# A change to a kernel

A Trainium2 kernel in raw Bass. Each change is traced through the code before it is run; then its result is given, and at the end why.

## The inputs

From the reference program:

~~~python
kernel_name = 'mk_flamingo_gated_d1_seqx_r8_5c7a4e'
~~~

The reference program's inputs, by name, type and shape:

~~~text
x: float32 [4, 256, 256]
ctx_512: float32 [4, 256, 64]
g_xattn: float32 [1]
g_ffn: float32 [1]
L0_xattn_Wq: float32 [64, 64]
L0_xattn_Wk: float32 [64, 64]
L0_xattn_gamma_raw: float32 []
L0_ffn_gate_w: float32 [8, 256]
L0_ffn_w_gate: float32 [8, 256, 176]
L0_ffn_w_up: float32 [8, 256, 176]
L0_ffn_w_down: float32 [8, 176, 256]
L0_ffn_sw_gate: float32 [256, 704]
L0_ffn_sw_up: float32 [256, 704]
L0_ffn_sw_down: float32 [704, 256]
L0_ffn_shared_gate_w: float32 [256, 1]
~~~

## The kernel

This version passes the check below.

~~~python
from contextlib import ExitStack
import concourse.bass as bass
from concourse import mybir
ALU = mybir.AluOpType
ACT = mybir.ActivationFunctionType
F32 = mybir.dt.float32
F32R = mybir.dt.float32r
U32 = mybir.dt.uint32
P = 128
NB, NTOK, D, DC = 4, 256, 256, 64
KD = D // P
E, EI, SI = 8, 176, 704
MOE_CH = E * EI // P
CHUNKS = (E * EI + SI) // P
SH_CH = CHUNKS - MOE_CH
TAIL = E * EI + SI - CHUNKS * P
PAIRS = CHUNKS // 2
SLOTS = PAIRS + 1
TOPK = int(NTOK * 0.3)
ROUNDS = (TOPK + 7) // 8
EPS = 1e-5
CW = 10
TOPK_DONE = [1, 2, 4, 6, 8, ROUNDS]
C_SLOT = SH_CH // 2
C_SLOTS = PAIRS - C_SLOT
BIG = 3.0e38
assert 2 * PAIRS == CHUNKS and TAIL == 64 and NTOK == 2 * P
PIECE = 1024
PIECES = []
for _q in range(CHUNKS // 4):
    PIECES += [("gu", 4 * _q), ("gu", 4 * _q + 2), ("wd", 4 * _q)]
PIECES += [("tail", CHUNKS)]
C_IOTA, C_HALF, C_SCAL, C_GW = P, P + 8, P + 9, P + 12
CONST = C_GW + KD * CW
WCOLS = PIECE * (len(PIECES) - 1) + 512
RING = 5
EARLY = 7
WARM_LOAD, WARM_COPY, WARM_TOPK, WARM_Y = 7, 3, 7, 12
def gu_at(chunk):
    n = PIECES.index(("tail", CHUNKS) if chunk == CHUNKS else ("gu", chunk - chunk % 2))
    return n, n * PIECE + (0 if chunk == CHUNKS else 512 * (chunk % 2))
def wd_at(chunk):
    n = PIECES.index(("tail", CHUNKS) if chunk == CHUNKS else ("wd", chunk - chunk % 4))
    return n, n * PIECE + (256 if chunk == CHUNKS else 256 * (chunk % 4))
def is_expert(chunk):
    return SH_CH <= chunk < CHUNKS
def build(nc, x, qk_in, const, wpack, out):
    x_v = x.rearrange("b (r p) d -> p (b r) d", p=P)
    out_v = out.rearrange("b (r p) d -> p (b r) d", p=P)
    NSLOT = NB * SLOTS
    with ExitStack() as ctx:
        def sb(name, shape, dt=F32):
            return ctx.enter_context(nc.sbuf_tensor(name, shape, dt))
        def sem(name):
            return ctx.enter_context(nc.semaphore(name))
        def bank(name):
            return ctx.enter_context(nc.psum_tensor(name, [P, 512], F32))
        gate_ps = [bank("gate0"), bank("gate1")]
        up_ps = [bank("up0"), bank("up1")]
        sim_ps = bank("sim_ps")
        down_ps = [bank("down0"), bank("down1")]
        misc_ps = bank("misc")
        c_ps = sim_ps
        xs = sb("xs", [P, 2 * NB, D])
        qk_sb = sb("qk_sb", [DC, 2 * DC + NB * NTOK])
        w_qk = qk_sb[:, 0:2 * DC]
        ctxT = qk_sb[:, 2 * DC:]
        qT = sb("qT", [DC, NB * NTOK])
        kT = sb("kT", [DC, NB * NTOK])
        const_sb = sb("const_sb", [P, CONST])
        ident = const_sb[:, 0:P]
        iota8 = const_sb[:, C_IOTA:C_IOTA + 8]
        minus_half = const_sb[:, C_HALF:C_HALF + 1]
        scal_sb = const_sb[:, C_SCAL:C_SCAL + 3]
        gw_raw = const_sb[:, C_GW:C_GW + KD * CW]
        idle = sb("idle", [P, 512], mybir.dt.bfloat16)
        tscal = sb("tscal", [P, 3])
        coef = sb("coef", [P, 4])
        c_res, c_adj, c_ffn = coef[:, 1:2], coef[:, 2:3], tscal[:, 1:2]
        gw = sb("gw", [P, KD, 2 * CW], F32R)
        shared_w = sb("shared_w", [P, NB, 2])
        raw = sb("raw", [P, RING, PIECE])
        w_hi = sb("w_hi", [P, WCOLS], F32R)
        w_lo = sb("w_lo", [P, WCOLS], F32R)
        sim = sb("sim", [P, NB, 2, NTOK])
        work = sb("work", [P, 2, NTOK])
        top8 = sb("top8", [P, 2, 8])
        th1 = sb("th1", [P, 2, NTOK])
        adj = sb("adj", [P, 2, NTOK])
        st1 = sb("st1", [P, 2, 6])
        mv1 = sb("mv1", [P, NB, 2, 2])
        ln1 = sb("ln1", [P, NB, 4, 2])
        st2 = sb("st2", [P, 2, 6])
        mv2 = sb("mv2", [P, 2, 2])
        rs2 = sb("rs2", [P, 2, 2])
        y = sb("y", [P, 2, D])
        yT_hi = sb("yT_hi", [P, NB, 2 * NTOK], F32R)
        yT_lo = sb("yT_lo", [P, NB, 2 * NTOK], F32R)
        lg = sb("lg", [P, 2, CW])
        lmax = sb("lmax", [P, 2, 8])
        lidx = sb("lidx", [P, 2, 8], U32)
        lidf = sb("lidf", [P, 2, 2])
        dz = sb("dz", [P, 2, 2])
        tdz = sb("tdz", [P, 2, 2])
        wts = sb("wts", [P, 2, 3])
        pick = sb("pick", [P, 2, 2, E])
        comb = sb("comb", [P, 2, E])
        cT = sb("cT", [E, NTOK])
        c_sb = sb("c_sb", [P, 2, NTOK])
        act_in = sb("act_in", [P, 1])
        act_out = sb("act_out", [P, 1])
        silu_sb = sb("silu_sb", [P, 2, 512])
        h32 = sb("h32", [P, 2, 512])
        h_hi = sb("h_hi", [P, 3, 512], F32R)
        h_lo = sb("h_lo", [P, 3, 512], F32R)
        qk0_in, ctx_in, const_in = (sem(n) for n in ("qk0_in", "ctx_in", "const_in"))
        c_in = sem("c_in")
        x_in = [sem(f"x_in{b}") for b in range(NB)]
        raw_in = [sem(f"raw_in{s}") for s in range(RING)]
        out_sent = sem("out_sent")
        qk_ready, sim_ready, adjT_ready, yT_ready, logit_ready, cT_ready = (sem(n) for n in (
            "qk_ready", "sim_ready", "adjT_ready", "yT_ready", "logit_ready", "cT_ready"))
        gu_ready, down_done = sem("gu_ready"), sem("down_done")
        tscal_done, q_copied, sim_copied, tanh_done, th1_done, base_done = (sem(n) for n in (
            "tscal_done", "q_copied", "sim_copied", "tanh_done", "th1_done", "base_done"))
        yhi_done, tdz_done, cT_copied, silu_done, hhi_done, whi_done = (sem(n) for n in (
            "yhi_done", "tdz_done", "cT_copied", "silu_done", "hhi_done", "whi_done"))
        zeroed, xstat_step, mv1_done, topk_step, adj_done, x2a_done, x2_done = (sem(n) for n in (
            "zeroed", "xstat_step", "mv1_done", "topk_step", "adj_done", "x2a_done", "x2_done"))
        stat2_step, mv2_done, y_done, ylo_done, route_step, dz_done, comb_done = (sem(n) for n in (
            "stat2_step", "mv2_done", "y_done", "ylo_done", "route_step", "dz_done", "comb_done"))
        t2_done, hid_done, moe_added, out_done, k_copied, shared_done = (sem(n) for n in (
            "t2_done", "hid_done", "moe_added", "out_done", "k_copied", "shared_done"))
        lg_copied, tail_lo_done = sem("lg_copied"), sem("tail_lo_done")
        gw_split, coef_step, ln1_step, ln1_done = (sem(n) for n in (
            "gw_split", "coef_step", "ln1_step", "ln1_done"))
        rs2_step, rs2_done, wlo_done, hlo_done = (sem(n) for n in (
            "rs2_step", "rs2_done", "wlo_done", "hlo_done"))
        def later_sim_bank(b):
            return {1: sim_ps, 2: down_ps[0], 3: up_ps[1]}[b]
        def sim_bank(b, r):
            if b == 0:
                return (misc_ps, down_ps[1])[r][:, 0:NTOK]
            return later_sim_bank(b)[:, r * NTOK:(r + 1) * NTOK]
        def batches_of_sim(b):
            return b + 2
        def yT_bank(b, k):
            return down_ps[0][:, 0:NTOK] if b == 0 and k == 1 else misc_ps[:, k * NTOK:(k + 1) * NTOK]
        def halves_of_y(b, k):
            return 1 + k if b == 0 else b + 2
        def qk_bank(b):
            return (up_ps[1], gate_ps[0], gate_ps[1], up_ps[0])[b]
        def hidden_made(eng, s):
            if C_SLOT <= s % SLOTS < PAIRS:
                eng.wait_ge(hid_done, s // SLOTS * C_SLOTS + s % SLOTS - C_SLOT + 1)
            else:
                eng.wait_ge(t2_done, s + 1)
        def low_made(eng, s):
            if s % SLOTS == PAIRS:
                eng.wait_ge(tail_lo_done, s // SLOTS + 1)
            else:
                eng.wait_ge(hlo_done, s // SLOTS * PAIRS + s % SLOTS + 1)
        block = ctx.enter_context(nc.Block())
        @block.sync
        def _(sp):
            def spread_c(b):
                sp.wait_ge(cT_copied, b + 1)
                if b >= 2:
                    sp.wait_ge(hid_done, C_SLOTS * (b - 1))
                sp.dma_start(c_sb[:, b % 2, :], cT[:, None, :].to_broadcast([E, P // E, NTOK])).then_inc(c_in, 16)
            first = 2 * DC + NTOK
            sp.dma_start(qk_sb[:, 0:first], qk_in[:, 0:first]).then_inc(qk0_in, 16)
            sp.dma_start(xs[:, 0:2, :], x_v[:, 0:2, :]).then_inc(x_in[0], 16)
            for n in range(len(PIECES)):
                if n == len(PIECES) - 1:
                    spread_c(0)
                if n >= RING:
                    sp.wait_ge(wlo_done, n - RING + 1)
                w = min(PIECE, WCOLS - n * PIECE)
                sp.dma_start(raw[:, n % RING, 0:w], wpack[:, n * PIECE:n * PIECE + w]).then_inc(raw_in[n % RING], 16)
                if n == 0:
                    sp.dma_start(qk_sb[:, first:], qk_in[:, first:]).then_inc(ctx_in, 16)
                if 1 <= n < NB:
                    b = n
                    sp.dma_start(xs[:, 2 * b:2 * b + 2, :], x_v[:, 2 * b:2 * b + 2, :]).then_inc(x_in[b], 16)
            for b in range(NB):
                if b + 1 < NB:
                    spread_c(b + 1)
                for i in (2 * b, 2 * b + 1):
                    sp.wait_ge(out_done, i + 1)
                    sp.dma_start(out_v[:, i, :], xs[:, i, :]).then_inc(out_sent, 16)
            sp.wait_ge(out_sent, 16 * 2 * NB)
        @block.tensor
        def _(pe):
            def query_key(b, ps):
                pe.matmul(ps[:, 0:NTOK], w_qk, ctxT[:, b * NTOK:(b + 1) * NTOK],
                          start=True, stop=True).then_inc(qk_ready, 1)
            def similarity(b):
                pe.wait_ge(q_copied, b + 1)
                pe.wait_ge(k_copied, b + 1)
                for r in range(2):
                    i = 2 * b + r
                    pe.matmul(sim_bank(b, r), qT[:, i * P:(i + 1) * P], kT[:, b * NTOK:(b + 1) * NTOK],
                              start=True, stop=True).then_inc(sim_ready, 1)
            def transpose_adj(b):
                for c in range(2):
                    pe.wait_ge(adj_done, 2 * b + c + 1)
                    for r in range(2):
                        last = pe.transpose(misc_ps[:, r * NTOK + c * P:r * NTOK + (c + 1) * P],
                                            adj[:, c, r * P:(r + 1) * P], ident)
                last.then_inc(adjT_ready, 1)
            def transpose_y(b):
                for r in range(2):
                    pe.wait_ge(y_done, 2 * b + r + 1)
                    for k in range(KD):
                        half = pe.transpose(yT_bank(b, k)[:, r * P:(r + 1) * P], y[:, r, k * P:(k + 1) * P], ident)
                        if r == 1:
                            half.then_inc(yT_ready, 1)
            def logits(b):
                pe.wait_ge(yhi_done, halves_of_y(b, 1))
                pe.wait_ge(ylo_done, halves_of_y(b, 1))
                pe.wait_ge(gw_split, 2)
                for r in range(2):
                    for k in range(KD):
                        at = slice(k * NTOK + r * P, k * NTOK + (r + 1) * P)
                        base = r * 2 * CW
                        pe.matmul(misc_ps[:, base:base + 2 * CW], yT_hi[:, b, at], gw[:, k, :],
                                  start=(k == 0), stop=False, skip_group_check=True)
                        last = pe.matmul(misc_ps[:, base:base + CW], yT_lo[:, b, at], gw[:, k, 0:CW],
                                         start=False, stop=(k == KD - 1), skip_group_check=True)
                last.then_inc(logit_ready, 1)
            def transpose_comb(b):
                pe.wait_ge(comb_done, b + 1)
                for r in range(2):
                    last = pe.transpose(misc_ps[0:E, r * P:(r + 1) * P], comb[:, r, :], ident)
                last.then_inc(cT_ready, 1)
            def gate_up(s, between=None):
                g, m = s // SLOTS, s % SLOTS
                if s >= 2:
                    pe.wait_ge(silu_done, s - 1)
                    pe.wait_ge(t2_done, s - 1)
                chunks = (2 * m, 2 * m + 1) if m < PAIRS else (CHUNKS,)
                for q, c in enumerate(chunks):
                    n, col = gu_at(c)
                    if g == 0:
                        pe.wait_ge(whi_done, n + 1)
                        pe.wait_ge(wlo_done, n + 1)
                    banks = (gate_ps, up_ps) if m < PAIRS else (gate_ps,)
                    for y_part, made, parts in ((yT_hi, yhi_done, (w_hi, w_lo)), (yT_lo, ylo_done, (w_hi,))):
                        for half, dst in enumerate(banks):
                            for k in range(KD):
                                if m == 0 and q == 0 and half == 0:
                                    pe.wait_ge(made, halves_of_y(g, k))
                                wk = slice(col + (half * KD + k) * P, col + (half * KD + k + 1) * P)
                                for w in parts:
                                    last = pe.matmul(dst[s % 2][:, q * NTOK:(q + 1) * NTOK], w[:, wk],
                                                     y_part[:, g, k * NTOK:(k + 1) * NTOK],
                                                     start=(y_part is yT_hi and k == 0 and w is w_hi),
                                                     stop=(y_part is yT_lo and k == KD - 1))
                    if q == 0 and between is not None:
                        between()
                last.then_inc(gu_ready, 1)
            def down(s):
                g, m = s // SLOTS, s % SLOTS
                pe.wait_ge(hhi_done, s + 1)
                if m == 0 and g >= 1:
                    pe.wait_ge(out_done, 2 * g)
                if m == C_SLOT and g >= 1:
                    pe.wait_ge(moe_added, g)
                chunks = (2 * m, 2 * m + 1)
                if g == 0:
                    piece = wd_at(chunks[-1] if m < PAIRS else CHUNKS)[0]
                    pe.wait_ge(whi_done, piece + 1)
                    pe.wait_ge(wlo_done, piece + 1)
                if m == PAIRS:
                    col = wd_at(CHUNKS)[1]
                    for n, (rows, w) in enumerate(((slice(P - TAIL, P), w_lo), (slice(0, P), w_hi))):
                        if n == 1:
                            low_made(pe, s)
                        for r in range(2):
                            last = pe.matmul(down_ps[1][:, r * D:(r + 1) * D], h_hi[rows, s % 3, r * P:(r + 1) * P],
                                             w[rows, col:col + D], start=False, stop=(n == 1), skip_group_check=True)
                    last.then_inc(down_done, 1)
                    return
                for h, parts in ((h_hi, (w_hi, w_lo)), (h_lo, (w_hi,))):
                    if h is h_lo:
                        low_made(pe, s)
                    for q, c in enumerate(chunks):
                        wc = slice(wd_at(c)[1], wd_at(c)[1] + D)
                        for r in range(2):
                            for w in parts:
                                last = pe.matmul(down_ps[0 if is_expert(c) else 1][:, r * D:(r + 1) * D],
                                                 h[:, s % 3, q * NTOK + r * P:q * NTOK + (r + 1) * P], w[:, wc],
                                                 start=(c in (0, SH_CH) and r == 0 and h is h_hi and w is w_hi),
                                                 stop=(c == CHUNKS - 1 and h is h_lo),
                                                 skip_group_check=True)
                last.then_inc(down_done, 1)
            def keep_warm(n):
                for _ in range(n):
                    pe.matmul(gate_ps[0][:, :], idle[:, 0:P], idle[:, :], start=True, stop=True)
            pe.wait_ge(zeroed, 1)
            keep_warm(WARM_LOAD)
            pe.wait_ge(qk0_in, 16)
            query_key(0, qk_bank(0))
            keep_warm(WARM_COPY)
            similarity(0)
            pe.wait_ge(ctx_in, 16)
            for b in range(1, NB):
                query_key(b, qk_bank(b))
            for b in range(1, NB):
                similarity(b)
            pe.wait_ge(topk_step, 4 * (ROUNDS - 4))
            keep_warm(WARM_TOPK)
            pe.wait_ge(const_in, 16)
            transpose_adj(0)
            keep_warm(WARM_Y)
            pe.wait_ge(x2_done, 1)
            transpose_y(0)
            pe.wait_ge(sim_copied, batches_of_sim(NB - 1))
            for s in range(NSLOT):
                g, m = s // SLOTS, s % SLOTS
                gate_up(s, between={0: lambda: logits(g), 1: lambda: transpose_comb(g)}.get(m))
                if m == 8 and g + 1 < NB:
                    transpose_y(g + 1)
                if s >= 2:
                    down(s - 2)
                if m == 6 and g + 1 < NB:
                    pe.wait_ge(cT_copied, g + 1)
                    transpose_adj(g + 1)
            down(NSLOT - 2)
            down(NSLOT - 1)
        @block.scalar
        def _(act):
            def weights_hi(n):
                w = min(PIECE, WCOLS - n * PIECE)
                act.wait_ge(raw_in[n % RING], 16 * (n // RING + 1))
                act.activation(w_hi[:, n * PIECE:n * PIECE + w], raw[:, n % RING, 0:w], ACT.Copy).then_inc(whi_done, 1)
            def copy_q(b):
                act.wait_ge(qk_ready, b + 1)
                act.activation(qT[:, b * NTOK:(b + 1) * NTOK], qk_bank(b)[0:DC, 0:NTOK], ACT.Copy).then_inc(q_copied, 1)
            def copy_k(b):
                act.activation(kT[:, b * NTOK:(b + 1) * NTOK], qk_bank(b)[DC:2 * DC, 0:NTOK], ACT.Copy).then_inc(k_copied, 1)
            def copy_sim(b):
                if b == 0:
                    for r in range(2):
                        act.wait_ge(topk_step, 3 + r)
                        act.activation(sim[:, 0, r, :], sim_bank(0, r), ACT.Copy).then_inc(sim_copied, 1)
                else:
                    act.wait_ge(sim_ready, 2 * b + 2)
                    act.activation(sim[:, b, :, :], later_sim_bank(b)[:, :], ACT.Copy).then_inc(sim_copied, 1)
            def tanh_sim(b):
                act.wait_ge(sim_copied, batches_of_sim(b))
                if b >= 1:
                    act.wait_ge(adj_done, 2 * b)
                act.activation(th1[:, :, :], sim[:, b, :, :], ACT.Tanh, scale=1.0 / 32).then_inc(tanh_done, 1)
                act.wait_ge(tanh_done, b + 1)
                act.activation(th1[:, :, :], th1[:, :, :], ACT.Copy, bias=1.0).then_inc(th1_done, 1)
            def residual_base(b):
                act.wait_ge(ln1_done, b + 1)
                for r in range(2):
                    act.activation(xs[:, 2 * b + r, :], xs[:, 2 * b + r, :], ACT.Identity,
                                   bias=ln1[:, b, 3, r:r + 1], scale=ln1[:, b, 2, r:r + 1]).then_inc(base_done, 1)
            def split_y(b):
                if b == 0:
                    for k in range(KD):
                        act.wait_ge(yT_ready, k + 1)
                        act.activation(yT_hi[:, 0, k * NTOK:(k + 1) * NTOK], yT_bank(0, k), ACT.Copy).then_inc(yhi_done, 1)
                else:
                    act.wait_ge(yT_ready, KD * (b + 1))
                    act.activation(yT_hi[:, b, :], misc_ps[:, :], ACT.Copy).then_inc(yhi_done, 1)
            def copy_cT(b):
                act.wait_ge(cT_ready, b + 1)
                if b >= 1:
                    act.wait_ge(c_in, 16 * b)
                act.activation(cT[:, :], misc_ps[0:E, 0:NTOK], ACT.Copy).then_inc(cT_copied, 1)
            def silu(s):
                act.wait_ge(gu_ready, s + 1)
                if s >= 2:
                    act.wait_ge(t2_done, s - 1)
                if s % SLOTS < PAIRS:
                    act.activation(silu_sb[:, s % 2, :], gate_ps[s % 2][:, :], ACT.Silu).then_inc(silu_done, 1)
                else:
                    act.activation(silu_sb[P - TAIL:P, s % 2, 0:NTOK], gate_ps[s % 2][0:TAIL, 0:NTOK],
                                   ACT.Silu).then_inc(silu_done, 1)
            def hidden_hi(s):
                hidden_made(act, s)
                if s >= 3:
                    act.wait_ge(down_done, s - 2)
                rows, cols = (slice(0, P), 512) if s % SLOTS < PAIRS else (slice(P - TAIL, P), NTOK)
                act.activation(h_hi[rows, s % 3, 0:cols], h32[rows, s % 2, 0:cols], ACT.Copy).then_inc(hhi_done, 1)
            act.wait_ge(zeroed, 2)
            act.activation(act_out[:, :], act_in[:, :], ACT.Silu)
            act.wait_ge(const_in, 16)
            act.activation(tscal[:, 0:2], scal_sb[:, 0:2], ACT.Tanh).then_inc(tscal_done, 1)
            act.activation(tscal[:, 2:3], scal_sb[:, 2:3], ACT.Tanh, scale=0.5).then_inc(tscal_done, 1)
            copy_q(0)
            weights_hi(0)
            copy_sim(0)
            tanh_sim(0)
            for n in range(1, EARLY):
                weights_hi(n)
                if n == 1:
                    for b in range(1, NB):
                        copy_q(b)
                        copy_k(b)
                if n == 2:
                    residual_base(0)
                if 2 <= n <= NB:
                    copy_sim(n - 1)
            split_y(0)
            tanh_sim(1)
            for s in range(NSLOT):
                g, m = s // SLOTS, s % SLOTS
                if m == 0:
                    act.wait_ge(dz_done, g + 1)
                    act.activation(tdz[:, :, :], dz[:, :, :], ACT.Tanh, scale=0.5).then_inc(tdz_done, 1)
                if m == 1:
                    copy_cT(g)
                silu(s)
                if g == 0 and EARLY + m < len(PIECES):
                    weights_hi(EARLY + m)
                if m == 3 and g + 1 < NB:
                    residual_base(g + 1)
                if m == 8 and g + 1 < NB:
                    split_y(g + 1)
                if m == 8 and g + 1 < NB:
                    hidden_hi(s - 1)
                if m != 7 or g + 1 == NB:
                    hidden_hi(s)
                if m == 8 and g + 2 < NB:
                    tanh_sim(g + 2)
        @block.vector
        def _(dve):
            def stats(tile, st, mv, step, done, count):
                for r in range(2):
                    dve.bn_stats(st[:, r, :], tile[:, r, :]).then_inc(step, 1)
                for r in range(2):
                    dve.wait_ge(step, 2 * count + r + 1)
                    dve.bn_aggr(mv[:, r, :], st[:, r, :]).then_inc(done, 1)
            def x_stats(b):
                dve.wait_ge(x_in[b], 16)
                if b >= 1:
                    dve.wait_ge(mv1_done, 2 * b)
                stats(xs[:, 2 * b:2 * b + 2, :], st1, mv1[:, b, :, :], xstat_step, mv1_done, b)
            def topk_rounds(b, first, end):
                def follow(n):
                    if n >= 2:
                        dve.wait_ge(topk_step, n - 1)
                def source(k, r):
                    if k > 0:
                        return work[:, r, :]
                    return sim_bank(0, r) if b == 0 else sim[:, b, r, :]
                for k in range(first, end):
                    n = b * (4 * ROUNDS - 2) + 4 * k
                    for r in range(2):
                        if k == 0:
                            dve.wait_ge(*((sim_ready, r + 1) if b == 0 else (sim_copied, batches_of_sim(b))))
                        follow(n + r)
                        dve.max(top8[:, r, :], source(k, r)).then_inc(topk_step, 1)
                    if k < ROUNDS - 1:
                        for r in range(2):
                            follow(n + 2 + r)
                            dve.match_replace(work[:, r, :], top8[:, r, :], source(k, r),
                                              -BIG).then_inc(topk_step, 1)
            def adjacency(b):
                kth = TOPK - 8 * (ROUNDS - 1) - 1
                dve.wait_ge(th1_done, b + 1)
                if b >= 1:
                    dve.wait_ge(adjT_ready, b)
                for r in range(2):
                    dve.wait_ge(topk_step, (b + 1) * (4 * ROUNDS - 2) - 1 + r)
                    dve.scalar_tensor_tensor(adj[:, r, :], sim[:, b, r, :], top8[:, r, kth:kth + 1], th1[:, r, :],
                                             ALU.is_ge, ALU.mult).then_inc(adj_done, 1)
                dve.wait_ge(adj_done, 2 * (b + 1))
                dve.wait_ge(base_done, 2 * (b + 1))
                xb = xs[:, 2 * b:2 * b + 2, :]
                dve.scalar_tensor_tensor(xb, adj[:, :, :], c_adj, xb, ALU.mult, ALU.add).then_inc(x2a_done, 1)
            def finish_x2(b):
                xb = xs[:, 2 * b:2 * b + 2, :]
                dve.wait_ge(x2a_done, b + 1)
                dve.wait_ge(adjT_ready, b + 1)
                dve.scalar_tensor_tensor(xb, misc_ps[:, :].rearrange("p (r n) -> p r n", r=2), c_adj, xb,
                                         ALU.mult, ALU.add).then_inc(x2_done, 1)
                dve.wait_ge(x2_done, b + 1)
                stats(xb, st2, mv2, stat2_step, mv2_done, b)
            def normalise(b):
                dve.wait_ge(rs2_done, b + 1)
                if b >= 1:
                    dve.wait_ge(yT_ready, KD * b)
                for r in range(2):
                    dve.tensor_scalar(y[:, r, :], xs[:, 2 * b + r, :], mv2[:, r, 0:1], rs2[:, 1, r:r + 1],
                                      ALU.subtract, ALU.mult).then_inc(y_done, 1)
            def y_lo(b):
                if b == 0:
                    for k in range(KD):
                        at = slice(k * NTOK, (k + 1) * NTOK)
                        dve.wait_ge(yhi_done, halves_of_y(0, k))
                        dve.tensor_tensor(yT_lo[:, 0, at], yT_bank(0, k), yT_hi[:, 0, at].bitcast(F32),
                                          ALU.subtract).then_inc(ylo_done, 1)
                else:
                    dve.wait_ge(yhi_done, halves_of_y(b, 1))
                    dve.tensor_tensor(yT_lo[:, b, :], misc_ps[:, :], yT_hi[:, b, :].bitcast(F32),
                                      ALU.subtract).then_inc(ylo_done, 1)
            ROUTE = 11
            def route_first(b):
                n = b * ROUTE
                dve.wait_ge(logit_ready, b + 1)
                both = misc_ps[:, 0:4 * CW].rearrange("p (r h e) -> p r h e", r=2, h=2)
                dve.tensor_copy(lg[:, :, :], both[:, :, 0, :]).then_inc(lg_copied, 1)
                dve.wait_ge(lg_copied, b + 1)
                dve.tensor_tensor(lg[:, :, :], both[:, :, 1, :], lg[:, :, :], ALU.add).then_inc(route_step, 1)
                dve.wait_ge(route_step, n + 1)
                for r in range(2):
                    dve.max(lmax[:, r, :], lg[:, r, 0:E]).then_inc(route_step, 1)
                dve.wait_ge(route_step, n + 3)
                dve.tensor_tensor(dz[:, :, 1:2], lmax[:, :, 0:1], lmax[:, :, 1:2], ALU.subtract).then_inc(route_step, 1)
                dve.wait_ge(route_step, n + 4)
                dve.tensor_copy(dz[:, :, 0:1], lg[:, :, E:E + 1]).then_inc(dz_done, 1)
                for r in range(2):
                    dve.max_index(lidx[:, r, :], lmax[:, r, :], lg[:, r, 0:E]).then_inc(route_step, 1)
                dve.wait_ge(route_step, n + 6)
                dve.tensor_copy(lidf[:, :, :], lidx[:, :, 0:2]).then_inc(route_step, 1)
                dve.wait_ge(route_step, n + 7)
                dve.tensor_tensor(pick[:, :, :, :], iota8[:, None, None, :].to_broadcast([P, 2, 2, E]),
                                  lidf[:, :, :, None].to_broadcast([P, 2, 2, E]), ALU.is_equal).then_inc(route_step, 1)
            def route_second(b):
                n = b * ROUTE + 8
                dve.wait_ge(tdz_done, b + 1)
                dve.tensor_scalar(wts[:, :, 0:2], tdz[:, :, :], 0.5, 0.5, ALU.mult, ALU.add).then_inc(route_step, 1)
                dve.tensor_scalar(wts[:, :, 2:3], tdz[:, :, 1:2], -0.5, 0.5, ALU.mult, ALU.add).then_inc(route_step, 1)
                dve.wait_ge(route_step, n + 2)
                dve.tensor_tensor(pick[:, :, :, :], pick[:, :, :, :], wts[:, :, 1:3, None].to_broadcast([P, 2, 2, E]),
                                  ALU.mult).then_inc(route_step, 1)
                dve.wait_ge(route_step, n + 3)
                if b >= 1:
                    dve.wait_ge(cT_ready, b)
                dve.tensor_tensor(comb[:, :, :], pick[:, :, 0, :], pick[:, :, 1, :], ALU.add).then_inc(comb_done, 1)
                dve.tensor_scalar(shared_w[:, b, :], wts[:, :, 0], c_ffn, None, ALU.mult).then_inc(shared_done, 1)
            def hidden_up(s):
                g, m = s // SLOTS, s % SLOTS
                rows, cols, up = (slice(0, P), 512, up_ps) if m < PAIRS else (slice(P - TAIL, P), NTOK, gate_ps)
                dve.wait_ge(silu_done, s + 1)
                if s >= 2:
                    low_made(dve, s - 2)
                h = h32[rows, s % 2, 0:cols]
                dve.tensor_tensor(h, silu_sb[rows, s % 2, 0:cols], up[s % 2][rows, 0:cols], ALU.mult).then_inc(t2_done, 1)
            def hidden_c(s):
                g, m = s // SLOTS, s % SLOTS
                if not C_SLOT <= m < PAIRS:
                    return
                first = max(2 * m, SH_CH)
                dve.wait_ge(t2_done, s + 1)
                dve.wait_ge(c_in, 16 * (g + 1))
                chunks = 2 * m + 2 - first
                h = h32[:, s % 2, (first - 2 * m) * NTOK:2 * NTOK].rearrange("p (q n) -> p q n", n=NTOK)
                dve.tensor_tensor(h, h, c_sb[:, g % 2, None, :].to_broadcast([P, chunks, NTOK]),
                                  ALU.mult).then_inc(hid_done, 1)
            def tail_lo(g):
                s = g * SLOTS + PAIRS
                dve.wait_ge(hhi_done, s + 1)
                dve.wait_ge(down_done, s - 2)
                dve.tensor_tensor(h_hi[0:TAIL, s % 3, 0:NTOK], h32[P - TAIL:P, s % 2, 0:NTOK],
                                  h_hi[P - TAIL:P, s % 3, 0:NTOK].bitcast(F32), ALU.subtract).then_inc(tail_lo_done, 1)
            def add_moe(b):
                xb = xs[:, 2 * b:2 * b + 2, :]
                dve.wait_ge(down_done, SLOTS * b + PAIRS)
                dve.scalar_tensor_tensor(xb, down_ps[0][:, :].rearrange("p (r n) -> p r n", r=2), c_ffn, xb,
                                         ALU.mult, ALU.add).then_inc(moe_added, 1)
            def add_shared(b):
                dve.wait_ge(moe_added, b + 1)
                dve.wait_ge(shared_done, b + 1)
                dve.wait_ge(down_done, SLOTS * (b + 1))
                for r in range(2):
                    xr = xs[:, 2 * b + r, :]
                    dve.scalar_tensor_tensor(xr, down_ps[1][:, r * D:(r + 1) * D], shared_w[:, b, r:r + 1], xr,
                                             ALU.mult, ALU.add).then_inc(out_done, 1)
            dve.memset(idle[:, :], 0.0).then_inc(zeroed, 1)
            dve.memset(act_in[:, :], 0.0).then_inc(zeroed, 1)
            dve.wait_ge(qk_ready, 1)
            dve.tensor_copy(kT[:, 0:NTOK], qk_bank(0)[DC:2 * DC, 0:NTOK]).then_inc(k_copied, 1)
            x_stats(0)
            topk_rounds(0, 0, ROUNDS)
            adjacency(0)
            finish_x2(0)
            x_stats(1)
            normalise(0)
            y_lo(0)
            for s in range(NSLOT):
                g, m = s // SLOTS, s % SLOTS
                b = g + 1
                if m == 0:
                    if b < NB:
                        topk_rounds(b, 0, 1)
                    if g >= 1:
                        tail_lo(g - 1)
                    route_first(g)
                    route_second(g)
                if 2 < m < 5 and b < NB:
                    topk_rounds(b, *TOPK_DONE[m:m + 2])
                if m == 7 and b < NB:
                    finish_x2(b)
                    if b + 1 < NB:
                        x_stats(b + 1)
                    normalise(b)
                if m == 8 and b < NB:
                    y_lo(b)
                hidden_up(s)
                hidden_c(s)
                if m == 0 and g >= 1:
                    add_moe(g - 1)
                if m == 1 and g >= 1:
                    add_shared(g - 1)
                if m <= 2 and b < NB:
                    topk_rounds(b, *TOPK_DONE[m:m + 2])
                if m == 5 and b < NB:
                    adjacency(b)
            tail_lo(NB - 1)
            add_moe(NB - 1)
            add_shared(NB - 1)
        @block.gpsimd
        def _(pool):
            def ln1_coefficients(b):
                v = ln1[:, b, :, :]
                n = 4 * b
                pool.wait_ge(mv1_done, 2 * (b + 1))
                pool.tensor_scalar(v[:, 0, :], mv1[:, b, :, 1], EPS, None, ALU.add).then_inc(ln1_step, 1)
                pool.wait_ge(ln1_step, n + 1)
                pool.tensor_tensor(v[:, 1, :], v[:, 0, :], half_col, ALU.pow).then_inc(ln1_step, 1)
                pool.wait_ge(ln1_step, n + 2)
                pool.tensor_scalar(v[:, 1, :], v[:, 1, :], c_res, None, ALU.mult).then_inc(ln1_step, 1)
                pool.wait_ge(ln1_step, n + 3)
                pool.tensor_scalar(v[:, 2, :], v[:, 1, :], 1.0, None, ALU.add)
                pool.tensor_tensor(v[:, 3, :], v[:, 1, :], mv1[:, b, :, 0], ALU.mult).then_inc(ln1_step, 1)
                pool.wait_ge(ln1_step, n + 4)
                pool.tensor_scalar(v[:, 3, :], v[:, 3, :], -1.0, None, ALU.mult).then_inc(ln1_done, 1)
            def rstd2(b):
                pool.wait_ge(mv2_done, 2 * (b + 1))
                pool.tensor_scalar(rs2[:, 0, :], mv2[:, :, 1], EPS, None, ALU.add).then_inc(rs2_step, 1)
                pool.wait_ge(rs2_step, b + 1)
                pool.tensor_tensor(rs2[:, 1, :], rs2[:, 0, :], half_col, ALU.pow).then_inc(rs2_done, 1)
            def weights_lo(n):
                w = min(PIECE, WCOLS - n * PIECE)
                cols = slice(n * PIECE, n * PIECE + w)
                pool.wait_ge(whi_done, n + 1)
                pool.tensor_tensor(w_lo[:, cols], raw[:, n % RING, 0:w], w_hi[:, cols].bitcast(F32),
                                   ALU.subtract).then_inc(wlo_done, 1)
            def hidden_lo(s):
                pool.wait_ge(hhi_done, s + 1)
                pool.tensor_tensor(h_lo[:, s % 3, :], h32[:, s % 2, :], h_hi[:, s % 3, :].bitcast(F32),
                                   ALU.subtract).then_inc(hlo_done, 1)
            half_col = minus_half.to_broadcast([P, 2])
            pool.dma_start(const_sb[:, :], const).then_inc(const_in, 16)
            pool.wait_ge(tscal_done, 2)
            pool.tensor_scalar(coef[:, 3:4], tscal[:, 2:3], 0.125, 0.125, ALU.mult, ALU.add).then_inc(coef_step, 1)
            pool.tensor_scalar(coef[:, 0:1], tscal[:, 2:3], -0.5, 0.5, ALU.mult, ALU.add).then_inc(coef_step, 1)
            pool.wait_ge(coef_step, 2)
            pool.tensor_tensor(coef[:, 2:3], coef[:, 3:4], tscal[:, 0:1], ALU.mult).then_inc(coef_step, 1)
            pool.tensor_tensor(coef[:, 1:2], coef[:, 0:1], tscal[:, 0:1], ALU.mult).then_inc(coef_step, 1)
            pool.wait_ge(coef_step, 4)
            ln1_coefficients(0)
            gw_in = gw_raw.rearrange("p (k e) -> p k e", k=KD)
            pool.tensor_copy(gw[:, :, 0:CW], gw_in).then_inc(gw_split, 1)
            pool.wait_ge(gw_split, 1)
            pool.tensor_tensor(gw[:, :, CW:2 * CW], gw_in, gw[:, :, 0:CW].bitcast(F32), ALU.subtract).then_inc(gw_split, 1)
            for n in range(EARLY):
                weights_lo(n)
                if n == EARLY - 2:
                    rstd2(0)
            ln1_coefficients(1)
            for s in range(NSLOT):
                g, m = s // SLOTS, s % SLOTS
                if m == 7 and g + 1 < NB:
                    rstd2(g + 1)
                if m < PAIRS:
                    hidden_lo(s)
                if g == 0 and EARLY + m < len(PIECES):
                    weights_lo(EARLY + m)
                if m == 1 and g >= 1 and g + 1 < NB:
                    ln1_coefficients(g + 1)
_SHAPE = (NB, NTOK, D)
def kernel(x, ctx_512, g_xattn, g_ffn, L0_xattn_Wq, L0_xattn_Wk, L0_xattn_gamma_raw, L0_ffn_gate_w, L0_ffn_w_gate,
           L0_ffn_w_up, L0_ffn_w_down, L0_ffn_sw_gate, L0_ffn_sw_up, L0_ffn_sw_down, L0_ffn_shared_gate_w):
    import numpy as np
    import concourse.bacc as bacc
    from concourse.bass_utils import run_bass_kernel_spmd
    f = np.float32
    a = np.asarray
    def side_by_side(shared, experts):
        rows = experts.reshape(D, E, MOE_CH, P // E).transpose(0, 2, 1, 3).reshape(D, E * EI)
        return np.concatenate([shared[:, :SH_CH * P], rows, shared[:, SH_CH * P:]], axis=1)
    gate = side_by_side(a(L0_ffn_sw_gate), a(L0_ffn_w_gate).transpose(1, 0, 2))
    up = side_by_side(a(L0_ffn_sw_up), a(L0_ffn_w_up).transpose(1, 0, 2))
    down = side_by_side(a(L0_ffn_sw_down).T, a(L0_ffn_w_down).transpose(2, 0, 1)).T
    whole = CHUNKS * P
    gu = np.stack([gate[:, :whole], up[:, :whole]]).reshape(2, KD, P, CHUNKS, P).transpose(2, 3, 0, 1, 4)
    wd = down[:whole].reshape(CHUNKS, P, D).transpose(1, 0, 2)
    wpack = np.zeros((P, WCOLS), f)
    for n, (kind, c) in enumerate(PIECES):
        at = n * PIECE
        if kind == "gu":
            wpack[:, at:at + PIECE] = gu[:, c:c + 2].reshape(P, PIECE)
        elif kind == "wd":
            wpack[:, at:at + PIECE] = wd[:, c:c + 4].reshape(P, PIECE)
        else:
            both = np.concatenate([gate[:, whole:], up[:, whole:]], axis=1)
            wpack[:, at:at + 256] = both.reshape(KD, P, P).transpose(1, 0, 2).reshape(P, KD * P)
            wpack[:, at + 256:at + 512] = np.tile(down[whole:], (2, 1))
    const = np.zeros((P, CONST), f)
    const[:, 0:P] = np.eye(P, dtype=f)
    const[:, C_IOTA:C_IOTA + 8] = np.arange(8, dtype=f)
    const[:, C_HALF] = -0.5
    for n, v in enumerate((g_xattn, g_ffn, L0_xattn_gamma_raw)):
        const[:, C_SCAL + n] = a(v).reshape(-1)[0]
    gw = const[:, C_GW:].reshape(P, KD, CW)
    gw[:, :, 0:E] = a(L0_ffn_gate_w).T.reshape(KD, P, E).transpose(1, 0, 2)
    gw[:, :, E] = a(L0_ffn_shared_gate_w).reshape(KD, P).T
    const[:, C_GW:] = gw.reshape(P, KD * CW)
    arrays = {
        "x": np.ascontiguousarray(x),
        "qk_in": np.concatenate([a(L0_xattn_Wq).T, a(L0_xattn_Wk).T,
                                 a(ctx_512).transpose(2, 0, 1).reshape(DC, NB * NTOK)], axis=1),
        "const": const,
        "wpack": wpack,
    }
    nc = bacc.Bacc("TRN2", target_bir_lowering=False, num_devices=1)
    aps = [nc.dram_tensor(n, v.shape, mybir.dt.from_np(v.dtype), kind="ExternalInput").ap() for n, v in arrays.items()]
    out = nc.dram_tensor("out", _SHAPE, F32, kind="ExternalOutput").ap()
    build(nc, *aps, out)
    r = run_bass_kernel_spmd(nc, [arrays], core_ids=[0])
    return r.results[0]["out"]
~~~

## The check

Each version is built for the chip and then run in the instruction-level simulator with its race detector on. The run must end, and the outputs must be finite and agree with the reference within bounds. A version can fail by a data race, a semaphore race, a deadlock, NaN or inf, wrong values, a read of memory that it has not written, or a refusal by the build. The simulator fills memory that was never written with NaN and refuses most reads of bytes that still belong to an earlier tile.

## Change 1, to the kernel above

~~~diff
--- before.py
+++ after.py
@@ -35,6 +35,7 @@
 WCOLS = PIECE * (len(PIECES) - 1) + 512
 RING = 5
 EARLY = 7
+QUIET = 4
 WARM_LOAD, WARM_COPY, WARM_TOPK, WARM_Y = 7, 3, 7, 12
 def gu_at(chunk):
     n = PIECES.index(("tail", CHUNKS) if chunk == CHUNKS else ("gu", chunk - chunk % 2))
@@ -663,9 +664,10 @@
             pool.wait_ge(gw_split, 1)
             pool.tensor_tensor(gw[:, :, CW:2 * CW], gw_in, gw[:, :, 0:CW].bitcast(F32), ALU.subtract).then_inc(gw_split, 1)
             for n in range(EARLY):
+                if n == QUIET:
+                    rstd2(0)
+                    pool.wait_ge(y_done, 2)
                 weights_lo(n)
-                if n == EARLY - 2:
-                    rstd2(0)
             ln1_coefficients(1)
             for s in range(NSLOT):
                 g, m = s // SLOTS, s % SLOTS
~~~

### Trace

1. The diff has three parts.
 - Hunk 1 adds the Python constant `QUIET = 4`. It touches no memory.
 - Hunk 2, added lines: in the Pool loop `for n in range(EARLY)`, at n = 4 and ahead of `weights_lo(4)`, it runs `rstd2(0)` (reads `mv2`, writes `rs2`, uses `mv2_done`, `rs2_step`, `rs2_done`) and then `pool.wait_ge(y_done, 2)`.
 - Hunk 2, removed lines: the old `rstd2(0)` after `weights_lo(5)` goes.

2. New Pool order: `gw` split, `weights_lo(0..3)`, `rstd2(0)`, wait y_done ≥ 2, `weights_lo(4..6)`, `ln1_coefficients(1)`, then the slot loop. `rstd2(0)` still runs exactly once, since n = 4 is within range(7). `QUIET` is a module constant defined before `build` runs.

3. Does the new wait close a cycle? y_done reaches 2 through `normalise(0)`, two increments on the Vector queue. That waits `rs2_done` ≥ 1, which the Pool now supplies just before its own wait, so the Pool is not waiting for something behind itself. With the two lines in the opposite order it would have hung. What remains is whether anything ahead of `normalise(0)` needs `wlo_done` ≥ 5 or a later Pool product.

4. Vector queue before `normalise(0)`:
 - `kT` copy (qk_ready 1) and `x_stats(0)` (x_in[0]).
 - `topk_rounds(0, 0, 10)` (sim_ready 1 and 2, own topk_step).
 - `adjacency(0)` (th1_done 1, base_done 2).
 - `finish_x2(0)` (adjT_ready 1).
 - `x_stats(1)` (x_in[1], mv1_done 2).
 
 None of these names `wlo_done`, `ylo_done` or a later Pool semaphore. base_done depends on `ln1_done` ≥ 1, which `ln1_coefficients(0)` gives before the loop.

5. Scalar queue: th1_done 1 comes from `tanh_sim(0)`, after `weights_hi(0)` and `copy_sim(0)`, which need raw_in[0] = 16 and topk_step 3 and 4. `residual_base(0)` comes at n = 2, after `weights_hi(2)` and the n = 1 copies for batches 1..3. Those copies need qk_ready 2..4, which the PE produces after ctx_in and `similarity(0)`. Pieces 0..2 are issued without any ring wait. So the Scalar path to base_done is free of the stalled Pool work.

6. Tensor queue: adjT_ready 1 comes from `transpose_adj(0)`. It follows `similarity(1..3)` (q_copied and k_copied up to 4), topk_step ≥ 4·(10−4) = 24 out of the 38 that batch 0 posts, const_in, and adj_done 1 and 2. The waits on whi and wlo first appear in `gate_up(0)`, after `transpose_y(0)`. Hence nothing there waits for the stalled Pool work.

7. SP ring: piece n ≥ 5 waits `wlo_done` ≥ n−4. Pool counts 1..4 come before the stall, so pieces 5, 6, 7 and 8 can issue; piece 9 needs count 5 and holds. Does the hold trap an x load or the context? `ctx_in` is issued at n = 0 and x_in[1..3] at n = 1..3, all earlier. `spread_c(0)` sits at n = 12 and serves slots only. `weights_hi(5)` and `weights_hi(6)` need pieces whose ring waits are wlo 1 and 2, both satisfied. The first four `weights_lo` need whi_done 1..4: ACT's n = 1..3 work gates them on items of steps 4 and 5 and, through `copy_sim(1)`, on sim_ready 4. In ACT order `copy_sim(1)` and `copy_sim(2)` stand before `weights_hi(4)`, and `copy_sim(1)` needs sim_ready 4, which the PE gives after ctx_in and ACT's n = 1 copies.

8. mv2 and rs2 data: `stats(xb, st2, mv2, ...)` posts mv2_done 1 and 2, and `rstd2(0)` waits 2 (2·(0+1)). Its second instruction waits rs2_step 1 between write and read, as the Trainium skill asks for Pool after Pool through SBUF. `half_col` comes from `const_sb`, and the earlier tscal_done wait rests on ACT's const_in wait, a chain unchanged by the move. `normalise(0)` waits rs2_done 1. The next write of `rs2`, `rstd2(1)`, is at g = 0, m = 7 after mv2_done 4, which `finish_x2(1)` posts after `normalise(0)` in the same Vector queue and with x2 waits between.

9. Do delayed `weights_lo(4..6)` lose their sources? Slot 4 of `raw` is refilled by piece 9, waiting wlo 5; slots 0 and 1 by pieces 10 and 11, waiting 6 and 7. Each refill follows the read it must follow. Consumers in `gate_up` and `down` wait wlo_done piece+1 and simply start later.

10. Semaphore question: y_done is raised only by the Vector engine, in order, and never cleared. Count 3 comes from `normalise(1)`, which needs rs2_done 2 from the Pool, well after this wait. So only the intended increments satisfy ≥ 2. After release, `ln1_coefficients(1)` needs mv1_done 4, posted by `x_stats(1)` ahead of `normalise(0)`.

11. Forecast: the change delays three residue computations and nothing else. The riskiest addition is `pool.wait_ge(y_done, 2)`. It is closed by `rstd2(0)` on the line above it, and by the ring holding only at piece 9, beyond every early load. A pass is expected.

Verdict before the run: it passes the check (chance of passing: 96 in 100).

### Result

The version failed with a data race.

~~~text
PsumBankConflict: PSUM bank conflict (core 0): PE WRITE(down0) and the earlier Activation READ(down0) both use PSUM bank 5, partitions 0-31, and nothing orders them: the earlier instruction is Activation instruction #22 and engine PE is only synchronized with Activation instructions through #21.
Prior Instruction I-1717 : ACT Activation wait:S[sim_ready]>=6 out=[dt.float32@sim_set+1024:[[2048, 128], [1, 512]]] in=[dt.float32@down0_set:[[512, 128], [1, 512]], 0, 1, 0] func=ActivationFunctionType.Copy  update:S[sim_copied]++1
Current Instruction I-171 :  PE Matmult out=[dt.float32@down0_set:[[512, 128], [1, 128]]] in=[dt.float32@const_sb_set:[[160, 128], [1, 128]], dt.float32@y_set+128:[[512, 128], [1, 128]]] start_tensor_calc=True stop_tensor_calc=True is_transpose=True tile_size=(128, 128) tile_position=(0, 0) 
~~~

## Trying a fix

The PE write is the k = 1 transpose of `transpose_y(0)`, since `yT_bank(0, 1)` lies in `down_ps[0]`. The earlier read is `copy_sim(2)`, which waits sim_ready ≥ 6 on that bank. Counting activations in queue order, `weights_hi(3)` is #21 and `copy_sim(2)` is #22. No PE wait before the transpose names that copy. Formerly the order came indirectly: whi_done 6, `weights_lo(5)`, `rstd2(0)`, `normalise(0)`, y_done. The change's `if n == QUIET:` puts `rstd2(0)` behind `weights_lo(3)` only, so the chain reaches whi_done 4, which is #21. Step 8 called the move harmless after following only `mv2` and `rs2`. With both kept in `down_ps[0]`, a repair must order `copy_sim(2)` before the PE write. A wait on sim_copied ≥ `batches_of_sim(2)`, which is 4, at the writer does so and keeps the Pool move.

~~~diff
--- before.py
+++ after.py
@@ -317,4 +317,5 @@
             keep_warm(WARM_Y)
             pe.wait_ge(x2_done, 1)
+            pe.wait_ge(sim_copied, batches_of_sim(2))
             transpose_y(0)
             pe.wait_ge(sim_copied, batches_of_sim(NB - 1))
~~~

Count 4 of sim_copied is two from batch 0 and one each from batches 1 and 2, all raised in order by the Scalar queue, so it covers #22. `copy_sim(2)` needs only products the PE gives before this wait, so no cycle appears. `copy_sim(3)` reads `up_ps[1]`, still guarded by the later wait for 5. The remaining risk is another order that the old `rstd2(0)` position carried; the `misc_ps` and `gate_ps` users have their own waits. Chance of passing: 94 in 100.

The patched version passed the check.

The run confirms that the added wait orders the Scalar read before the PE write and that the moved `rstd2(0)` passes; it was not run on a chip. The patch cures the fault and keeps the whole change. It also holds the first k = 0 transpose, into `misc_ps`; a wait before k = 1 inside `transpose_y` would be narrower.

Two statements in the try need correcting:
- Step 8 is said to follow "only `mv2` and `rs2`". It also followed `half_col`, and it did not call the whole move harmless; the claim "nothing else" stands in step 11.
- `copy_sim(2)` is said to need "only products the PE gives". It also stands behind waits for zeroed, const_in, raw_in, topk_step and ln1_done, and none of the counts awaited there needs `transpose_y(0)`.

## Why change 1 failed

The deciding rule is that a semaphore wait proves only what is ordered before the increments it counts, on their own queue or through the waits ahead of them. In the passing kernel the removed placement was the protection, while the explicit `sim_copied` wait stood after `transpose_y(0)`.

The Trainium skill's PSUM page adds that hardware does not arbitrate a TensorE write against a ScalarE read in one bank and quadrant. If they overlap, a run on a chip can end in a `PSUM_COLLISION` error with wrong data read.

The trace in hindsight. No step asked which ordering the removed `if n == EARLY - 2` placement supplied. Step 6 placed the first whi and wlo waits after `transpose_y(0)` and used that only to exclude deadlock; it never opened `yT_bank`. Step 7 noted that `copy_sim(2)` stands before `weights_hi(4)`, and that the first four `weights_lo` need whi_done 4, but did not ask whether that count covers the copy. Comparing `yT_bank` with `later_sim_bank`, and noting that `pe.wait_ge(sim_copied, batches_of_sim(NB - 1))` comes after `transpose_y(0)`, would have shown the gap.

Step 11's "delays three residue computations and nothing else" is false: `rstd2(0)` loses the whi_done 5 and 6 waits ahead of it. The same step called `pool.wait_ge(y_done, 2)` the riskiest addition, but the patched version keeps that wait and passes. Step 8 also overstated the Trainium skill, whose Pool rule concerns partitions written by a different core; these two instructions use the same partitions.

To carry over. When an instruction moves ahead of waits on its queue, list what those waits had proved for its downstream consumers, and check every buffer and PSUM bank that those consumers reuse.
